# A change to a kernel

A Trainium2 kernel in raw Bass. Each change is traced through the code before it is run; then its result is given, and at the end why.

## The inputs

The reference program's inputs, by name, type and shape:

~~~text
x: float32 [32, 128, 128]
ctx_1024: float32 [32, 128, 128]
L0_attn_W_q: float32 [128, 128]
L0_attn_W_k: float32 [128, 128]
L0_attn_W_v: float32 [128, 128]
L0_attn_W_o: float32 [128, 128]
L0_attn_W_down_kv: float32 [128, 32]
L0_attn_W_up_k: float32 [32, 128]
L0_attn_W_up_v: float32 [32, 128]
L0_xattn_Wv: float32 [128, 128]
L0_xattn_bv: float32 [128]
L0_xattn_Wo: float32 [128, 128]
L0_xattn_bo: float32 [128]
L0_ffn_ln_g: float32 [128]
L0_ffn_ln_b: float32 [128]
L0_ffn_router_w: float32 [128, 8]
L0_ffn_eg: float32 [8, 128]
L0_ffn_eb: float32 [8, 128]
L0_ffn_W1: float32 [8, 128, 512]
L0_ffn_b1: float32 [8, 512]
L0_ffn_W2: float32 [8, 128, 512]
L0_ffn_b2: float32 [8, 512]
L0_ffn_Wo: float32 [8, 512, 128]
L0_ffn_bo: float32 [8, 128]
~~~

## The kernel

This version passes the check below. Parts that the changes do not touch are left out, as marked.

~~~python
from contextlib import ExitStack
import concourse.bass as bass
from concourse import mybir
F32 = mybir.dt.float32
I32 = mybir.dt.int32
U32 = mybir.dt.uint32
ALU = mybir.AluOpType
ACT = mybir.ActivationFunctionType
AX = mybir.AxisListType
P = 128
EPS = 1e-5
LAMBDA = 0.01
NEG = -3.0e38
def decoder_layer(nc, x, ctx_in, W_q, W_k, W_v, W_o, W_down, W_upk, W_upv, xWv, xbv, xWo, xbo,
                  ln_g, ln_b, router, eg, eb, W1, b1, W2, b2, Wo, bo, out):
    B, S, D = x.shape
    assert S == P and D == P
    H = 16
    HD = D // H
    DL = W_down.shape[1]
    HALF = H // 2
    E, _, HID = W1.shape
    CH = HID // P
    GH = 32 // HD
    GRP = H // GH
    SCALE = float(D) ** -0.5
    TILE = 2 * P
# ... lines 28 to 34 stand in the diff
    LATE = FULLS - FULL
    kind = [2] * (FULL + LATE - 2 * (E - 1)) + [2, 2, 1] * (E - 1)
    assert len(kind) == TILES and sum(kind) * P == 2 * N + (E - 1) * P
# ... lines 38 to 44 stand in the diff
    with ExitStack() as es:
        def sb(name, shape, dt=F32):
            return es.enter_context(nc.sbuf_tensor(name, shape, dt))
        def sem(name):
            return es.enter_context(nc.semaphore(name))
        xall = sb("xall", [P, B, D])
        call = sb("call", [P, B, D])
        xhat = sb("xhat", [P, B, RW])
# ... lines 53 to 55 left out
        ident = sb("ident", [P, P])
# ... lines 57 to 68 left out
        mhalf = sb("mhalf", [P, 4])
        eps_col = sb("eps_col", [P, 4])
# ... lines 71 to 102 left out
        top = sb("top", [P, B, E])
# ... lines 104 to 111 left out
        fill = sb("fill", [P, 2, RW])
        thr = sb("thr", [P, 2 * MAXT]); tile_no = sb("tile_no", [P, TILES])
        iota_i = sb("iota_i", [P, B + 2 + 2 * E + 2 * MAXT + TILES], I32)
        ps_s = es.enter_context(nc.psum_tensor("ps_s", [P, 2, 4, S], F32))
        ps_t = es.enter_context(nc.psum_tensor("ps_t", [P, 2, 512], F32))
        ps_a = es.enter_context(nc.psum_tensor("ps_a", [P, 512], F32))
        ps_m = es.enter_context(nc.psum_tensor("ps_m", [P, 3, 4, P], F32))
# ... lines 119 to 134 left out
        mixed = sem("mixed"); decayq = [sem(f"decayed{i}") for i in range(4)]
        sums_inv = sem("sums_inv"); attT_ready = sem("attT_ready"); projected = sem("projected")
        stat1 = sem("stat1"); mean1 = sem("mean1"); eps1 = sem("eps1"); rstd1 = sem("rstd1"); x1_ready = sem("x1_ready"); x1b_ready = sem("x1b_ready")
        c_trans = sem("c_trans"); cT_ready = sem("cT_ready"); vp_done = sem("vp_done"); vpT_ready = sem("vpT_ready")
        gram = sem("gram"); gm_ready = sem("gm_ready"); gmax_ready = sem("gmax_ready"); gexp = sem("gexp")
        ginv = sem("ginv"); gA_ready = sem("gA_ready")
        o_done = sem("o_done"); oT_ready = sem("oT_ready"); x_out = sem("x_out")
        stat2 = sem("stat2"); mean2 = sem("mean2"); eps2 = sem("eps2"); nm_ready = sem("nm_ready"); nm1_ready = sem("nm1_ready"); gained = sem("gained"); scaled = sem("scaled"); rstd2 = sem("rstd2"); x2_ready = sem("x2_ready")
        xc_ready = sem("xc_ready"); xf_ready = sem("xf_ready")
        stat4 = sem("stat4"); mean4 = sem("mean4"); eps4 = sem("eps4"); rstd4 = sem("rstd4"); xhat_ready = sem("xhat_ready")
        f_trans = sem("f_trans"); fT_ready = sem("fT_ready"); routed = sem("routed")
# ... lines 146 to 152 stand in the diff
        def ever(b):
            return 0 <= b < B
# ... lines 155 to 170 stand in the diff
        mine = sb("mine", [P, 2]); dest = sb("dest", [P, TILES, 2], U32)
        prt = sb("prt", [P, 3, PRM]); bot = sb("bot", [P, 3, D])
        xg = sb("xg", [P, 2, TILE])
        x2c = sb("x2c", [P, CH, TILE]); sil = sb("sil", [P, CH, TILE]); hid = sb("hid", [P, 2, CH, TILE])
        yt = sb("yt", [P, 2, 2, D])
        w_in = [sem("w_in0"), sem("w_in1")]; wo_in = [sem("wo_in0"), sem("wo_in1")]; s_in = [sem("s_in0"), sem("s_in1")]
        p_in = sem("p_in"); b_in = sem("b_in"); s_trans = sem("s_trans"); xg_ready = sem("xg_ready")
        up = sem("up"); biased = sem("biased"); clipped = sem("clipped"); silued = sem("silued")
        gated = sem("gated"); hid_ready = sem("hid_ready"); down = sem("down"); y_sum = sem("y_sum")
# ... lines 180 to 195 stand in the diff
        ps_x1 = [t[:, 2:4, :].rearrange("p a b -> p (a b)") for t in banks]
        def ps_y(n):
            return ps_m[:, 1 if n < MIXED else n % 2, 0:2, :].rearrange("p a b -> p (a b)")
# ... lines 199 to 205 left out
        def has(i, lag):
            return 0 <= i - lag < TILES
        with nc.Block() as block:
            @block.sync
            def _(sp):
# ... lines 211 to 219 left out
                sp.dma_start(gain_row[:, :], ln_g.rearrange("(a n) -> a n", a=1).to_broadcast([P, D])).then_inc(ld_p, 16)
                sp.dma_start(offset_row[:, :], ln_b.rearrange("(a n) -> a n", a=1).to_broadcast([P, D])).then_inc(ld_p, 16)
                sp.dma_start(router_w[:, :], router).then_inc(ld_p, 16)
                def spread_keys(b):
# ... lines 224 to 229 left out
                    before(sp, scored, 2 * (b - 3) + 2)
# ... lines 231 to 245 stand in the diff
                    if i + 2 == 0:
                        sp.wait_ge(scattered, 32 * EARLY)
                    if i + 2 == FULL:
                        sp.wait_ge(rt_tab, 4)
                        sp.wait_ge(scattered, 32 * B)
# ... lines 251 to 255 left out
                    if has(i, 0):
                        down_one = expert(i)
                    if has(i, -2):
# ... lines 259 to 264 stand in the diff
                    if has(i, -1):
# ... lines 266 to 269 left out
                        sp.dma_start(w1t[:, q, :], W1[up_one].rearrange("a d h -> (a d) h")).then_inc(w_in[q], 16)
# ... lines 271 to 283 stand in the diff
                sp.wait_ge(stored, 16 * B // 2)
            @block.gpsimd
            def _(pool):
                pool.memset(ident[:, :], 0.0).then_inc(cst, 1)
                pool.wait_ge(cst, 1)
                pool.affine_select(out=ident[:, :], in_=ident[:, :], compare_op=ALU.not_equal, fill=1.0,
                                   base=0, pattern=[[-1, P]], channel_multiplier=1).then_inc(cst, 1)
                pool.iota(setup[:, 7, :].bitcast(I32), pattern=[[-1, P]], base=0, channel_multiplier=1).then_inc(cst, 1)
                pool.memset(blkneg[:, :, :], 0.0).then_inc(cst, 1)
                pool.wait_ge(cst, 4)
                pool.affine_select(out=blkneg[:, :, :], in_=blkneg[:, :, :], compare_op=ALU.is_ge, fill=NEG,
                                   base=0, pattern=[[-HD, H], [0, HD]], channel_multiplier=1).then_inc(cst, 1)
                pool.wait_ge(cst, 5)
                pool.affine_select(out=blkneg[:, :, :], in_=blkneg[:, :, :], compare_op=ALU.is_ge, fill=NEG,
                                   base=HD - 1, pattern=[[HD, H], [0, HD]], channel_multiplier=-1).then_inc(cst, 1)
                pool.memset(mhalf[:, :], -0.5).then_inc(cst, 1)
                pool.memset(eps_col[:, :], EPS).then_inc(cst, 1)
                pool.memset(shift2[:, 0:1], EPS).then_inc(cst, 1)
                pool.memset(shift2[:, 1:2], EPS * EPS / (1.0 + EPS)).then_inc(cst, 1)
# ... lines 303 to 311 stand in the diff
                c = B + 2 + 2 * E
                pool.iota(iota_i[:, c:c + 2 * MAXT], pattern=[[P, 2 * MAXT]], base=0, channel_multiplier=0).then_inc(rcst, 1)
                pool.iota(iota_i[:, c + 2 * MAXT:c + 2 * MAXT + TILES], pattern=[[1, TILES]], base=0,
                          channel_multiplier=0).then_inc(rcst, 1)
                pool.wait_ge(rcst, 8)
                pool.affine_select(out=earlier[:, :], in_=ones[:, :], compare_op=ALU.is_ge, fill=0.0,
                                   base=-1, pattern=[[1, P]], channel_multiplier=-1).then_inc(rcst, 1)
# ... lines 319 to 324 stand in the diff
                pool.memset(line[:, :, :, 0:1], 0.0)
                pool.memset(line[:, 0, :, E + 1:E + 2], 2.0 * E * N)
                pool.memset(line[:, 1, :, E + 1:E + 2], float((E - 1) * N)).then_inc(line_ends, 1)
                pool.tensor_copy(cum[:, :], iota_i[:, B + 2 + E:B + 2 + 2 * E]).then_inc(rcst, 1)
                pool.tensor_copy(thr[:, :], iota_i[:, c:c + 2 * MAXT]).then_inc(rcst, 1)
                pool.tensor_copy(tile_no[:, :], iota_i[:, c + 2 * MAXT:c + 2 * MAXT + TILES]).then_inc(rcst, 1)
                pool.wait_ge(rcst, 16)
                def rstd1_of(b):
                    pool.wait_ge(mean1, b + 1)
                    before(pool, x1_ready, b)
                    pool.tensor_tensor(rs1[:, :], mv1[:, 1:2], eps_col[:, 0:1], ALU.add).then_inc(eps1, 1)
# ... lines 336 to 380 left out
                def count(b):
                    pool.wait_ge(ranked, b + 1)
                    pool.wait_ge(both_ready, b + 1)
                    pool.tensor_tensor(cum[:, :], cum[:, :], both[:, :], ALU.add).then_inc(cum_ready, 1)
                def place(b):
                    pool.wait_ge(row_ready, b + 1)
                    pool.tensor_copy(pos[:, b, :], row_f[:, b % 2, :]).then_inc(pos_ready, 1)
                def scatter(b):
                    if b == 0:
                        pool.wait_ge(filled, 16 * E)
                    if b == EARLY:
                        pool.wait_ge(scattered, 32 * EARLY)
# ... lines 393 to 401 stand in the diff
                    if has(i, -1):
                        n = i + 1
                        if n == 0:
                            pool.wait_ge(rt_tab, 1)
                            pool.wait_ge(ld_e, 16 * (3 + 2 * CH))
                        if n == FULL:
                            pool.wait_ge(rt_tab, 3)
# ... lines 409 to 412 left out
                        before(pool, y_sum, n - 2)
# ... lines 414 to 427 stand in the diff
                    if (i, place_) == (0, 2): place(B - 6); scatter(B - 6)
                    if (i, place_) == (1, 1): rstd1_of(B - 1)
                    if (i, place_) == (1, 2): rstd4_of(B - 3); biased_sum(B - 1)
                    if (i, place_) == (2, 0): rstd2_of(B - 2); count(B - 5)
                    if (i, place_) == (2, 2): router_rows(B - 2); place(B - 5); scatter(B - 5)
                    if (i, place_) == (3, 2): choices(B - 4); tag(B - 4)
                    if (i, place_) == (4, 2): rstd4_of(B - 2)
                    if (i, place_) == (5, 0): rstd2_of(B - 1); count(B - 4)
                    if (i, place_) == (5, 1): router_rows(B - 1)
                    if (i, place_) == (5, 2): place(B - 4); scatter(B - 4); choices(B - 3); tag(B - 3)
# ... lines 438 to 448 stand in the diff
                    if ever(s - 6): tag(s - 6)
# ... lines 450 to 458 left out
                    if s == -1:
                        pool.wait_ge(k_spread[0], 16)
# ... lines 461 to 466 stand in the diff
                            pool.dma_start(params[:, :, 1:2], eb.rearrange("e (p a) -> p e a", a=1)).then_inc(ld_e, 16)
# ... lines 468 to 472 left out
                        pool.dma_start(bo_rows[:, :, :],
                                       bo.rearrange("(a e) d -> a e d", a=1).to_broadcast([P, E, D])).then_inc(ld_e, 16)
# ... lines 475 to 486 stand in the diff
                pe.wait_ge(cst, 2)
                pe.wait_ge(su_v, 1)
                pe.transpose(m0a, setup[:, 0, :], ident[:, :]).then_inc(su_p, 1)
                pe.wait_ge(su_a, 1)
                pe.matmul(ps_m[0:DL, 0, 0, :], setup[:, 4, 0:DL], setup[:, 1, :], start=True, stop=True).then_inc(su_p, 1)
# ... lines 492 to 717 left out
                for s in range(first_step, B + 1):
# ... lines 719 to 742 left out
                    if ever(s - 1): mix_sums(s - 1)
# ... lines 744 to 758 stand in the diff
                    return act.activation(out, in_, ACT.Copy)
# ... lines 760 to 826 left out
                def exp_heads(b):
                    slot = 2 * (b % 2)
                    act.wait_ge(maxed0, b + 1)
                    for h in range(HALF):
                        done = act.activation(sc[:, slot, h, :], sc[:, slot, h, :], ACT.Exp, bias=rowmax[:, slot, h:h + 1])
# ... lines 832 to 840 left out
                def norm1(b):
# ... lines 842 to 845 left out
                    act.activation(x1[:, b % 2, :], m0a, ACT.Identity, bias=nm1[:, 0:1], scale=rs1[:, 0:1]).then_inc(x1_ready, 1)
                def norm4(b):
                    act.wait_ge(xf_ready, b + 1)
                    act.wait_ge(nm_ready, b + 1)
                    act.activation(xhat[:, b, 0:D], xf[:, b % 2, :], ACT.Identity, bias=nm4[:, 0:1],
                                   scale=rs4[:, 0:1]).then_inc(xhat_ready, 1)
                def copy_p(b, i):
                    act.wait_ge(p_trans[i], b + 1)
                    before(act, mixed, b)
                    copy(pT[:, i, :], ps_t[:, i % 2, :]).then_inc(pT_ready[i], 1)
                def gram_exp(b):
# ... lines 857 to 876 stand in the diff
                        before(act, silued, 2 * (i - 1) + c // 2 + 1)
                    w = P * kind[i]
                    act.activation(x2c[:, c, 0:w], ps_x2[c][:, 0:w], ACT.Identity,
                                   bias=prt[:, i % 3, 2 + CH + c:3 + CH + c]).then_inc(biased, 1)
                def silu(i, h):
                    act.wait_ge(clipped, 2 * i + h + 1)
                    before(act, gated, CH * (i - 1) + 2 * h + 2)
                    w = P * kind[i]
                    act.activation(sil[:, 2 * h:2 * h + 2, 0:w], x2c[:, 2 * h:2 * h + 2, 0:w], ACT.Silu).then_inc(silued, 1)
# ... lines 886 to 892 stand in the diff
                    if (i, place) == (1, 3): norm1(B - 1)
# ... lines 894 to 900 stand in the diff
                    if (i, place) == (6, 1): copy_f(B - 2)
# ... lines 902 to 910 stand in the diff
                    if has(i, 1):
                        silu(i - 1, 1)
# ... lines 913 to 929 stand in the diff
# ... lines 930 to 940 left out
# ... lines 941 to 952 stand in the diff
# ... lines 953 to 956 left out
                dve.tensor_copy(gm[:, :], setup[:, 7, :].bitcast(I32)).then_inc(su_v, 1)
# ... lines 958 to 960 left out
                dve.memset(pick[:, :].rearrange("p (r w) -> p r w", r=GRP)[:, :, 0:HD], 1.0).then_inc(picked, 1)
# ... lines 962 to 1029 left out
                def centred(b):
                    dve.wait_ge(mean2, b + 1)
                    if b == 0:
                        dve.wait_ge(ld_p, 16 * 5)
                        dve.tensor_scalar(gain_row[:, :], gain_row[:, :], (1.0 + EPS) ** -0.5, None, ALU.mult).then_inc(gained, 1)
                        dve.wait_ge(gained, 1)
                    before(dve, xf_ready, b - 1)
                    dve.scalar_tensor_tensor(out=xc[:, b % 2, :], in0=m2a, scalar=mv2[:, 0:1], in1=gain_row[:, :],
                                             op0=ALU.subtract, op1=ALU.mult).then_inc(xc_ready, 1)
                def norm2(b):
                    dve.wait_ge(rstd2, b + 1)
                    dve.tensor_scalar(xall[:, b, :], m2a, mv2[:, 0:1], rs2[:, 0:1],
                                      ALU.subtract, ALU.mult).then_inc(x2_ready, 1)
                def stats4(b):
                    dve.wait_ge(xf_ready, b + 1)
                    before(dve, mean4, b)
                    dve.bn_stats(st4[:, :], xf[:, b % 2, :]).then_inc(stat4, 1)
                def aggr4(b):
                    dve.wait_ge(stat4, b + 1)
                    before(dve, nm_ready, b)
                    dve.bn_aggr(mv4[:, :], st4[:, :]).then_inc(mean4, 1)
                def shift4(b):
                    dve.wait_ge(rstd4, b + 1)
                    before(dve, xhat_ready, b)
                    dve.scalar_tensor_tensor(out=nm4[:, :], in0=mv4[:, 0:1], scalar=-1.0, in1=rs4[:, :],
                                             op0=ALU.mult, op1=ALU.mult).then_inc(nm_ready, 1)
# ... lines 1056 to 1078 left out
                def row_of(b):
                    dve.wait_ge(rank_read, b + 1)
                    before(dve, pos_ready, b - 1)
                    dve.tensor_reduce(row_f[:, b % 2, :], rnk[:, b % 2, :, :], AX.X, ALU.add).then_inc(row_ready, 1)
                count = [0]
                def link(ins):
                    count[0] += 1
                    ins.then_inc(rt, 1)
                    dve.wait_ge(rt, count[0])
# ... lines 1088 to 1099 left out
                def early_experts():
# ... lines 1101 to 1104 left out
                    dve.tensor_copy(texp[:, 0:FULL], ecol[0:1, 0:FULL]).then_inc(rt_tab, 1)
                def early_steps():
                    link(dve.tensor_scalar(lowest[:, :], base[:, :], -float(TILE), None, ALU.mult))
                    link(dve.scalar_tensor_tensor(out=lowest[:, :], in0=iota_e[:, :], scalar=float(N), in1=lowest[:, :],
                                                  op0=ALU.mult, op1=ALU.add))
# ... lines 1110 to 1121 stand in the diff
                REST = TILES - FULL
                def late_counts():
                    dve.wait_ge(rt_cnt, 1)
                    dve.wait_ge(line_ends, 1)
# ... lines 1126 to 1155 left out
                def late_starts():
# ... lines 1157 to 1162 left out
                    link(dve.scalar_tensor_tensor(out=line[:, 0, 1, 1:E + 1], in0=lowest[:, :], scalar=float(P),
                                                  in1=row0[:, :], op0=ALU.mult, op1=ALU.add))
                def late_steps():
                    link(dve.tensor_tensor(rise[:, :, :, :], line[:, :, :, 1:E + 2], line[:, :, :, 0:E + 1], ALU.subtract))
# ... lines 1167 to 1190 stand in the diff
                    dve.tensor_scalar(two, two, 20.0, -20.0,
                                      ALU.min, ALU.max).then_inc(clipped, 1)
                def gate(i, h, par):
# ... lines 1194 to 1196 left out
                    for c in (2 * h, 2 * h + 1):
                        dve.scalar_tensor_tensor(out=hid[:, par, c, 0:w], in0=ps_x1[c][:, 0:w],
                                                 scalar=prt[:, i % 3, 2 + c:3 + c], in1=sil[:, c, 0:w], op0=ALU.add, op1=ALU.mult).then_inc(gated, 1)
# ... lines 1200 to 1202 left out
                def sum_y(i, par):
# ... lines 1204 to 1207 left out
                    dve.tensor_tensor(yt[:, par, 0:a, :], ps_y(i)[:, 0:a * D].rearrange("p (a d) -> p a d", a=a),
                                      bot[:, i % 3, :].unsqueeze(1).to_broadcast([P, a, D]), ALU.add).then_inc(y_sum, 1)
                    dve.wait_ge(y_sum, i + 1)
                    dve.tensor_scalar(yt[:, par, 0:a, :], yt[:, par, 0:a, :], 1e4, -1e4,
                                      ALU.min, ALU.max).then_inc(y_ready, 1)
                def take_rows(n):
# ... lines 1214 to 1216 left out
                    before(dve, up, CH * (n - 1))
# ... lines 1218 to 1242 stand in the diff
                    if (i, place) == (6, 3): own_rank(B - 3)
                    if (i, place) == (7, 1): row_of(B - 3); best(B - 2); best_index(B - 2); one_hot(B - 2); shift4(B - 1)
                    if (i, place) == (7, 4): own_rank(B - 2)
                    if (i, place) == (8, 1): row_of(B - 2)
# ... lines 1247 to 1253 stand in the diff
                    if (i, place) == (11, 3): late_starts()
# ... lines 1255 to 1275 left out
                for s in range(first_step, B):
# ... lines 1277 to 1280 left out
                    if ever(s - 4): aggr4(s - 4)
                    if ever(s - 2): gram_inv(s - 2)
# ... lines 1283 to 1288 stand in the diff
                    if ever(s + 2): decayed_scores(s + 2, 0)
# ... lines 1290 to 1303 left out
                    if s - 7 == EARLY: early_rows()
                    if ever(s + 2): decayed_scores(s + 2, 3)
                    if ever(s - 1) and s < B - 1: masked_gram(s - 1)
# ... lines 1307 to 1328 stand in the diff
        'L0_ffn_W2', 'L0_ffn_b2', 'L0_ffn_Wo', 'L0_ffn_bo']
_OUTS = [((32, 128, 128), 'float32')]
def kernel(**inputs):
# ... lines 1332 to 1346 left out
    got = tuple(r.results[0][f"out_{i}_dram"] for i in range(len(_OUTS)))
    return got[0]
~~~

## The check

Each version is built for the chip and then run in the instruction-level simulator with its race detector on. The run must end, and the outputs must be finite and agree with the reference within bounds. A version can fail by a data race, a semaphore race, a deadlock, NaN or inf, wrong values, a read of memory that it has not written, or a refusal by the build. The simulator fills memory that was never written with NaN and refuses most reads of bytes that still belong to an earlier tile.

## Change 1, to the kernel above

~~~diff
--- before.py
+++ after.py
@@ -28,7 +28,7 @@
     N = B * S
     TILES = 2 * N // TILE + E - 1
     MAXT = N // TILE
-    RW = D + 2
+    RW = D + 4
     EARLY = B - 9
     FULL = (2 * P * EARLY - E * (TILE - 1)) // TILE
     FULLS = 2 * N // TILE
@@ -38,7 +38,7 @@
     entry = [(0 if kind[n] == 2 else FULLS) + kind[:n].count(kind[n]) for n in range(TILES)]
     PRM = 2 + 2 * CH
     xs_dram = nc.dram_tensor("expert_in", [E * N, RW], F32)
-    ys_dram = nc.dram_tensor("expert_out", [2 * N + TILE, D], F32)
+    ys_dram = nc.dram_tensor("token_sum", [N + TILE, D], F32)
     KIMG_H = HD * GH * S + S
     KIMG = H * KIMG_H
     kimg = nc.dram_tensor("key_image", [2, KIMG], F32)
@@ -146,7 +146,7 @@
         top_ready = sem("top_ready"); logits_read = sem("logits_read"); oh_ready = sem("oh_ready")
         both_ready = sem("both_ready"); ranked = sem("ranked"); cum_ready = sem("cum_ready")
         rank_read = sem("rank_read"); row_ready = sem("row_ready"); pos_ready = sem("pos_ready"); tagged = sem("tagged")
-        line_ends = sem("line_ends"); eps5 = sem("eps5"); picked = sem("picked")
+        line_ends = sem("line_ends"); row_nos = sem("row_nos"); eps5 = sem("eps5"); picked = sem("picked")
         def before(eng, s, v):
             if v > 0:
                 eng.wait_ge(s, v)
@@ -155,16 +155,17 @@
         def upto(eng, s, b):
             before(eng, s, min(b, B - 1) + 1)
         first_step = -2
-        gate1 = sb("gate1", [P, B]); gate2 = sb("gate2", [P, B])
+        gsum2 = sb("gsum2", [P, 4]); weight = sb("weight", [P, TILES, 2])
+        no_row = sb("no_row", [P, 2, 2]); spare = sb("spare", [P, 2, 2]); no_row_i = sb("no_row_i", [P, 2, 2], I32); shared = sb("shared", [P, TILES])
         cnt = sb("cnt", [P, E]); need = sb("need", [P, E, 2 * MAXT])
         ntiles = sb("ntiles", [P, E]); used = sb("used", [P, E]); tile_end = sb("tile_end", [P, E]); base = sb("base", [P, E])
         lowest = sb("lowest", [P, E])
         halved = sb("halved", [P, 2, E]); over = sb("over", [P, E]); row0 = sb("row0", [P, E])
         fbase = sb("fbase", [P, E + 1]); hbase = sb("hbase", [P, E + 1])
         line = sb("line", [P, 2, 2, E + 2]); rise = sb("rise", [P, 2, 2, E + 1])
-        begun = sb("begun", [P, TILES, E + 1]); work = sb("work", [1, 2, TILES, E + 1])
+        begun = sb("begun", [P, TILES, E + 1]); work = sb("work", [P, 2, TILES, E + 1])
         ecol = sb("ecol", [P, TILES]); texp = sb("texp", [1, TILES], I32)
-        srow_f = sb("srow_f", [1, 2, TILES]); srow = sb("srow", [1, TILES], I32)
+        srow_f = sb("srow_f", [P, 2, TILES]); srow = sb("srow", [1, TILES], I32)
         rt = sem("rt"); rt_gap = sem("rt_gap"); rt_exp = sem("rt_exp"); rt_cnt = sem("rt_cnt"); rt_tab = sem("rt_tab")
         w1t = sb("w1t", [P, 2, HID]); w2t = sb("w2t", [P, 2, HID]); wot = sb("wot", [P, 2, CH, D])
         xst = sb("xst", [P, 2, 2, RW])
@@ -180,16 +181,12 @@
         y_ready = sem("y_ready"); y_out = sem("y_out")
         own = sem("own"); aimed = sem("aimed")
         LOADS = [(0, 2), (2, 2)] + [(t, 4) for t in range(4, B, 4)]
-        g12 = sb("g12", [P, 2, B, D])
         st5 = sb("st5", [P, B, 6]); mv5 = sb("mv5", [P, B, 2]); rs5 = sb("rs5", [P, B]); nm5 = sb("nm5", [P, B])
         got = [sem(f"got{i}") for i in range(len(LOADS))]; stored = sem("stored")
-        gates_ready = sem("gates_ready"); spread = sem("spread"); summed = sem("summed")
+        weighed = sem("weighed"); weighed0 = sem("weighed0"); y_gated = sem("y_gated")
+        kept = sem("kept"); dumped = sem("dumped"); gate_exp = sem("gate_exp"); gate_ready = sem("gate_ready")
         stat5 = sem("stat5"); mean5 = sem("mean5"); rstd5 = sem("rstd5")
         nm5_ready = sem("nm5_ready"); fin_ready = sem("fin_ready")
-        diag = [call[:, :, :], xhat[:, :, 0:D]]
-        def sum_bank(t):
-            return (ps_s[:, 0, 0, :], ps_s[:, 1, 0, :], ps_t[:, 0, 0:D], ps_t[:, 1, 0:D], ps_a[:, 0:D],
-                    ps_m[:, 0, 0, :], ps_m[:, 1, 0, :], ps_m[:, 2, 0, :])[t % 8]
         MIXED = 8
         banks = [ps_s[:, 0], ps_s[:, 1]] + [ps_t[:, k, :].rearrange("p (a b) -> p a b", a=4) for k in (1, 0)]
         ps_x2 = [t[:, 0:2, :].rearrange("p a b -> p (a b)") for t in banks]
@@ -231,15 +228,24 @@
                     sp.dma_start(kbd[:, b % 3, :, :].rearrange("p j s -> p (j s)"),
                                  bass.AP(img.tensor, img.offset, [[GH * KIMG_H, P // 32], [GH * S, 32], [1, GH * S]])
                                  ).then_inc(k_spread[b % 2], 16)
+                def keep(b):
+                    if b == EARLY:
+                        sp.wait_ge(kept, 16 * EARLY)
+                    sp.wait_ge(x2_ready, b + 1)
+                    sp.dma_start(ys_dram[0:N, :].rearrange("(p b) d -> p b d", p=P)[:, b, :], xall[:, b, :]).then_inc(kept, 16)
                 sp.wait_ge(k_clear, 32)
                 for b in range(B):
                     spread_keys(b)
+                    if ever(b - 5):
+                        keep(b - 5)
                     if b == 1:
                         sp.dma_start(call[:, 0:4, :], ctx_in[0:4].rearrange("b s d -> s b d")).then_inc(ld_c, 16)
                     if b % 4 == 2 and b + 2 < B:
                         n = b + 2
                         sp.dma_start(xall[:, n:n + 4, :], x[n:n + 4].rearrange("b s d -> s b d")).then_inc(ld_x, 16)
                         sp.dma_start(call[:, n:n + 4, :], ctx_in[n:n + 4].rearrange("b s d -> s b d")).then_inc(ld_c, 16)
+                for b in range(B - 5, B - 3):
+                    keep(b)
                 def expert(n):
                     return bass.ds(sp.value_load(texp[0:1, entry[n]:entry[n] + 1], min_val=0, max_val=E - 1), 1)
                 def step(i, par):
@@ -259,6 +265,7 @@
                         n = i + 2
                         before(sp, s_trans, n - 1)
                         before(sp, aimed, n - 1)
+                        before(sp, weighed, n - 1)
                         sp.dma_start(xst[:, par, 0:kind[n], :],
                                      xs_dram[bass.ds(first, P * kind[n]), :].rearrange("(p a) d -> p a d", a=kind[n])
                                      ).then_inc(s_in[par], 16)
@@ -271,13 +278,18 @@
                     if has(i, 0):
                         before(sp, down, CH * (i - 1))
                         sp.dma_start(wot[:, par, :, :], Wo[down_one].rearrange("a (c p) d -> (a p) c d", c=CH)).then_inc(wo_in[par], 16)
+                    if i == 1:
+                        keep(B - 3)
+                    if i == 5:
+                        keep(B - 2)
+                    if i == 8:
+                        keep(B - 1)
                 sp.wait_ge(rt_tab, 2)
                 tiles(step, -2, TILES - 1)
                 sp.wait_ge(y_out, outs(TILES))
                 for i, (t, n) in enumerate(LOADS):
-                    sp.dma_start(g12[:, :, t:t + n, :],
-                                 ys_dram[0:2 * N, :].rearrange("(k p b) d -> p k b d", k=2, p=P)[:, :, t:t + n, :]
-                                 ).then_inc(got[i], 16)
+                    sp.dma_start(xall[:, t:t + n, :],
+                                 ys_dram[0:N, :].rearrange("(p b) d -> p b d", p=P)[:, t:t + n, :]).then_inc(got[i], 16)
                 for t in range(0, B, 2):
                     sp.wait_ge(fin_ready, t + 2)
                     sp.dma_start(out[t:t + 2].rearrange("b s d -> s b d"), xall[:, t:t + 2, :]).then_inc(stored, 16)
@@ -303,9 +315,9 @@
                 pool.wait_ge(cst, 10)
                 pool.memset(ones[:, :], 1.0).then_inc(rcst, 1)
                 pool.memset(fill[:, :, :], 0.0).then_inc(rcst, 1)
-                pool.iota(iota_i[:, 0:B], pattern=[[1, B]], base=N, channel_multiplier=B).then_inc(rcst, 1)
+                pool.iota(iota_i[:, 0:B], pattern=[[1, B]], base=0, channel_multiplier=B).then_inc(rcst, 1)
                 c = B
-                pool.iota(iota_i[:, c:c + 2], pattern=[[1, 2]], base=2 * N, channel_multiplier=2).then_inc(rcst, 1)
+                pool.iota(iota_i[:, c:c + 2], pattern=[[1, 2]], base=N, channel_multiplier=2).then_inc(rcst, 1)
                 pool.iota(iota_i[:, c + 2:c + 2 + E], pattern=[[1, E]], base=0, channel_multiplier=0).then_inc(rcst, 1)
                 pool.iota(iota_i[:, c + 2 + E:c + 2 + 2 * E], pattern=[[N // P, E]], base=0,
                           channel_multiplier=0).then_inc(rcst, 1)
@@ -319,6 +331,12 @@
                 pool.tensor_copy(xhat[:, :, D], iota_i[:, 0:B]).then_inc(rcst, 1)
                 pool.tensor_copy(fill[:, :, D], iota_i[:, B:B + 2]).then_inc(rcst, 1)
                 pool.memset(fill[:, :, D + 1], -1.0).then_inc(rcst, 1)
+                pool.iota(no_row_i[:, 0, :], pattern=[[1, 2]], base=N, channel_multiplier=1).then_inc(row_nos, 1)
+                pool.iota(no_row_i[:, 1, :], pattern=[[1, 2]], base=N, channel_multiplier=2).then_inc(row_nos, 1)
+                pool.wait_ge(row_nos, 2)
+                pool.tensor_copy(spare[:, :, :], no_row_i[:, :, :]).then_inc(row_nos, 1)
+                pool.wait_ge(row_nos, 3)
+                pool.tensor_scalar(no_row[:, :, :], spare[:, :, :], -float(N), None, ALU.add).then_inc(row_nos, 1)
                 pool.tensor_copy(iota_e[:, :], iota_i[:, B + 2:B + 2 + E]).then_inc(rcst, 1)
                 pool.memset(fbase[:, 0:1], 0.0)
                 pool.memset(hbase[:, 0:1], 0.0)
@@ -393,9 +411,14 @@
                     pool.wait_ge(pos_ready, b + 1)
                     pool.wait_ge(xhat_ready, b + 1)
                     pool.wait_ge(tagged, b + 1)
+                    pool.wait_ge(gate_ready, b + 1)
                     for k in range(2):
                         pool.indirect_dma_start(xs_dram[:, :], bass.IndirectOffsetOnAxis(ap=pos[:, b, k:k + 1], axis=0),
                                                 xhat[:, b, :], None).then_inc(scattered, 16)
+                def weigh(n):
+                    a = kind[n]
+                    pool.wait_ge(weighed0, n + 1)
+                    pool.tensor_tensor(weight[:, n, 0:a], weight[:, n, 0:a], xst[:, n % 2, 0:a, D + 3], ALU.mult).then_inc(weighed, 1)
                 def expert_step(i):
                     par = i % 2
                     beside(i, 0)
@@ -414,14 +437,21 @@
                         pool.tensor_copy(bot[:, n % 3, :],
                                          bo_rows[:, bass.ds(e, 1), :].rearrange("p a n -> p (a n)")).then_inc(b_in, 1)
                     beside(i, 1)
+                    if has(i, -1):
+                        weigh(i + 1)
                     if has(i, 2):
                         n = i - 2
-                        pool.wait_ge(y_ready, n + 1)
+                        pool.wait_ge(y_gated, n + 1)
                         pool.wait_ge(aimed, n + 1)
+                        if n == 0:
+                            pool.wait_ge(dumped, 16)
+                            pool.wait_ge(kept, 16 * EARLY)
+                        if n == FULL:
+                            pool.wait_ge(kept, 16 * B)
                         before(pool, y_out, outs(n))
                         for a in range(kind[n]):
                             pool.indirect_dma_start(ys_dram[:, :], bass.IndirectOffsetOnAxis(ap=dest[:, n, a:a + 1], axis=0),
-                                                    yt[:, par, a, :], None).then_inc(y_out, 16)
+                                                    yt[:, par, a, :], None, compute_op=ALU.add).then_inc(y_out, 16)
                     beside(i, 2)
                 def beside(i, place_):
                     if (i, place_) == (0, 1): rstd4_of(B - 4); choices(B - 5); tag(B - 5)
@@ -438,11 +468,12 @@
                     if (i, place_) == (6, 1): rstd4_of(B - 1)
                     if (i, place_) == (6, 2): count(B - 3)
                     if (i, place_) == (7, 1): choices(B - 2); tag(B - 2); place(B - 3)
-                    if (i, place_) == (7, 2): scatter(B - 3); count(B - 2)
+                    if (i, place_) == (7, 2): count(B - 2)
                     if (i, place_) == (8, 1): choices(B - 1); tag(B - 1); place(B - 2)
-                    if (i, place_) == (8, 2): scatter(B - 2)
                     if (i, place_) == (9, 0): count(B - 1)
-                    if (i, place_) == (9, 2): place(B - 1); scatter(B - 1)
+                    if (i, place_) == (9, 1): scatter(B - 3)
+                    if (i, place_) == (9, 2): place(B - 1); scatter(B - 2)
+                    if (i, place_) == (10, 2): scatter(B - 1)
                 for s in range(first_step, B + 1):
                     if s == B: expert_step(-1)
                     if ever(s - 7): place(s - 7)
@@ -461,6 +492,7 @@
                         for e in range(E):
                             pool.dma_start(xs_dram[e * N:e * N + TILE, :].rearrange("(p a) d -> p a d", a=2),
                                            fill[:, :, :]).then_inc(filled, 16)
+                        pool.dma_start(ys_dram[N:N + TILE, :].rearrange("(p a) d -> p a d", a=2), fill[:, :, 0:D]).then_inc(dumped, 16)
                     if s == 0:
                         with nc.allow_non_contiguous_dma(reason="parameters of one element per partition, once"):
                             pool.dma_start(params[:, :, 0:1], eg.rearrange("e (p a) -> p e a", a=1)).then_inc(ld_e, 16)
@@ -475,12 +507,12 @@
                 for i in range(TILES + 2):
                     expert_step(i)
                 pool.wait_ge(y_out, outs(TILES))
-                for u in range(B // 2):
-                    two = slice(2 * u, 2 * u + 2)
-                    pool.wait_ge(mean5, 2 * u + 2)
-                    pool.tensor_tensor(rs5[:, two], mv5[:, two, 1], eps_col[:, 0:2], ALU.add).then_inc(eps5, 1)
+                for u in range(B // 4):
+                    four = slice(4 * u, 4 * u + 4)
+                    pool.wait_ge(mean5, 4 * u + 4)
+                    pool.tensor_tensor(rs5[:, four], mv5[:, four, 1], eps_col[:, 0:4], ALU.add).then_inc(eps5, 1)
                     pool.wait_ge(eps5, u + 1)
-                    pool.tensor_tensor(rs5[:, two], rs5[:, two], mhalf[:, 0:2], ALU.pow).then_inc(rstd5, 1)
+                    pool.tensor_tensor(rs5[:, four], rs5[:, four], mhalf[:, 0:4], ALU.pow).then_inc(rstd5, 1)
             @block.tensor
             def _(pe):
                 pe.wait_ge(ld_k, 16 * 5)
@@ -744,15 +776,6 @@
                     if ever(s): trans_p(s, 0)
                 for i in range(TILES + 1):
                     expert_step(i)
-                pe.wait_ge(y_sum, TILES)
-                pe.wait_ge(spread, 1)
-                for i, (t0, n) in enumerate(LOADS):
-                    pe.wait_ge(got[i], 16)
-                    for t in range(t0, t0 + n):
-                        before(pe, fin_ready, t - 7)
-                        pe.matmul(sum_bank(t), ident[:, :], xall[:, t, :], start=True, stop=False)
-                        pe.matmul(sum_bank(t), diag[0][:, t, :], g12[:, 0, t, :], start=False, stop=False)
-                        pe.matmul(sum_bank(t), diag[1][:, t, :], g12[:, 1, t, :], start=False, stop=True).then_inc(summed, 1)
             @block.scalar
             def _(act):
                 def copy(out, in_):
@@ -857,20 +880,17 @@
                     act.wait_ge(gmax_ready, b + 1)
                     before(act, gA_ready, b)
                     act.activation(gex[:, :], gm[:, :], ACT.Exp, bias=gmax[:, 0:1], accum_out=gsum[:, 0:1]).then_inc(gexp, 1)
-                def diagonals(k):
-                    if k == 0:
-                        act.wait_ge(gates_ready, 1)
-                        act.wait_ge(scattered, 32 * B)
-                        act.wait_ge(gram, B)
-                        act.wait_ge(c_trans, B)
-                    for m in range(3 * k, min(3 * k + 3, 2 * B)):
-                        done = act.activation(diag[m % 2][:, m // 2, :], ident[:, :], ACT.Copy,
-                                              scale=(gate1, gate2)[m % 2][:, m // 2:m // 2 + 1])
-                        if m == 2 * B - 1:
-                            done.then_inc(spread, 1)
-                def gate_exp():
-                    act.wait_ge(rt_gap, 1)
-                    act.activation(gate2[:, :], gate1[:, :], ACT.Exp).then_inc(rt_exp, 1)
+                def gates(b):
+                    act.wait_ge(top_ready, b + 1)
+                    before(act, gate_ready, b - 3)
+                    act.activation(xhat[:, b, D + 2:D + 4], top[:, b, 0:2], ACT.Exp, scale=-1.0, bias=top[:, b, 1:2],
+                                   accum_out=gsum2[:, b % 4:b % 4 + 1]).then_inc(gate_exp, 1)
+                def gate_rows(i):
+                    act.wait_ge(y_ready, i + 1)
+                    act.wait_ge(weighed, i + 1)
+                    for a in range(kind[i]):
+                        done = act.activation(yt[:, i % 2, a, :], yt[:, i % 2, a, :], ACT.Copy, scale=weight[:, i, a:a + 1])
+                    done.then_inc(y_gated, 1)
                 def bias(i, c, par):
                     act.wait_ge(up, CH * i + c + 1)
                     if c % 2 == 0:
@@ -886,7 +906,7 @@
                 def beside(i, place):
                     if (i, place) == (0, 1): norm4(B - 5); copy_f(B - 5); copy_c(B - 2)
                     if (i, place) == (0, 2): copy_vp(B - 2)
-                    if (i, place) == (0, 3): gram_exp(B - 2)
+                    if (i, place) == (0, 3): gram_exp(B - 2); gates(B - 5)
                     if (i, place) == (0, 4): second_weights(B - 2)
                     if (i, place) == (1, 1): norm4(B - 4)
                     if (i, place) == (1, 2): copy_o(B - 2)
@@ -894,7 +914,7 @@
                     if (i, place) == (2, 1): copy_f(B - 4); copy_c(B - 1)
                     if (i, place) == (2, 2): copy_vp(B - 1)
                     if (i, place) == (3, 1): norm4(B - 3)
-                    if (i, place) == (3, 2): gram_exp(B - 1)
+                    if (i, place) == (3, 2): gram_exp(B - 1); gates(B - 4)
                     if (i, place) == (3, 4): second_weights(B - 1)
                     if (i, place) == (4, 1): copy_o(B - 1)
                     if (i, place) == (5, 1): copy_f(B - 3)
@@ -902,9 +922,10 @@
                     if (i, place) == (6, 2): norm4(B - 2)
                     if (i, place) == (7, 1): copy_f(B - 1)
                     if (i, place) == (8, 1): norm4(B - 1)
+                    if (i, place) == (8, 4): gates(B - 3); gates(B - 2)
+                    if (i, place) == (9, 1): gates(B - 1)
                 def expert_step(i):
                     par = i % 2
-                    if i == 11: gate_exp()
                     if has(i, 0):
                         act.wait_ge(p_in, i + 1)
                         bias(i, 0, par)
@@ -913,17 +934,18 @@
                     beside(i, 1)
                     if has(i, 0):
                         bias(i, 1, par)
-                        if i >= FULL:
-                            diagonals(i - FULL)
                         beside(i, 2)
                         bias(i, 2, par)
                         silu(i, 0)
                         beside(i, 3)
                         bias(i, 3, par)
                         beside(i, 4)
+                    if has(i, 2):
+                        gate_rows(i - 2)
                 for s in range(first_step, B + 2):
                     if ever(s - 4): copy_vp(s - 4)
                     if ever(s - 7): norm4(s - 7)
+                    if ever(s - 7): gates(s - 7)
                     if ever(s - 4): gram_exp(s - 4)
                     if ever(s + 1): copy_k(s + 1)
                     if ever(s + 1): copy_q(s + 1)
@@ -941,12 +963,11 @@
                     if ever(s - 1): copy_p(s - 1, 0)
                     if ever(s - 1): copy_p(s - 1, 1)
                     if s == -1: other_weights()
-                for i in range(TILES + 1):
+                for i in range(TILES + 2):
                     expert_step(i)
                 for t in range(B):
-                    act.wait_ge(nm5_ready, t // 2 + 1)
-                    act.wait_ge(summed, t + 1)
-                    act.activation(xall[:, t, :], sum_bank(t), ACT.Identity, bias=nm5[:, t:t + 1],
+                    act.wait_ge(nm5_ready, t // 4 + 1)
+                    act.activation(xall[:, t, :], xall[:, t, :], ACT.Identity, bias=nm5[:, t:t + 1],
                                    scale=rs5[:, t:t + 1]).then_inc(fin_ready, 1)
             @block.vector
             def _(dve):
@@ -1110,12 +1131,12 @@
                     link(dve.tensor_tensor(cnt[:, 1:E], lowest[:, 1:E], lowest[:, 0:E - 1], ALU.subtract))
                     link(dve.tensor_copy(cnt[:, 0:1], lowest[:, 0:1]))
                 def early_rows():
-                    link(dve.tensor_tensor(work[:, 0, 0:FULL, 0:E], begun[0:1, 0:FULL, 0:E],
+                    link(dve.tensor_tensor(work[0:1, 0, 0:FULL, 0:E], begun[0:1, 0:FULL, 0:E],
                                            cnt[0:1, :].unsqueeze(1).to_broadcast([1, FULL, E]), ALU.mult))
-                    link(dve.tensor_reduce(srow_f[:, 0, 0:FULL], work[:, 0, 0:FULL, 0:E], AX.X, ALU.add))
-                    link(dve.scalar_tensor_tensor(out=srow_f[:, 0, 0:FULL], in0=tile_no[0:1, 0:FULL], scalar=float(TILE),
-                                                  in1=srow_f[:, 0, 0:FULL], op0=ALU.mult, op1=ALU.add))
-                    dve.tensor_copy(srow[:, 0:FULL], srow_f[:, 0, 0:FULL]).then_inc(rt_tab, 1)
+                    link(dve.tensor_reduce(srow_f[0:1, 0, 0:FULL], work[0:1, 0, 0:FULL, 0:E], AX.X, ALU.add))
+                    link(dve.scalar_tensor_tensor(out=srow_f[0:1, 0, 0:FULL], in0=tile_no[0:1, 0:FULL], scalar=float(TILE),
+                                                  in1=srow_f[0:1, 0, 0:FULL], op0=ALU.mult, op1=ALU.add))
+                    dve.tensor_copy(srow[:, 0:FULL], srow_f[0:1, 0, 0:FULL]).then_inc(rt_tab, 1)
                     link(dve.tensor_scalar(used[:, :], base[:, :], -1.0, float(FULL), ALU.mult, ALU.add))
                     link(dve.scalar_tensor_tensor(out=used[:, :], in0=used[:, :], scalar=0.0, in1=ntiles[:, :],
                                                   op0=ALU.max, op1=ALU.min))
@@ -1167,24 +1188,20 @@
                     for k, some in ((0, slice(0, LATE)), (1, slice(LATE, REST))):
                         n = some.stop - some.start
                         link(dve.tensor_tensor(work[:, :, some, :],
-                                               begun[0:1, some, :].unsqueeze(1).to_broadcast([1, 2, n, E + 1]),
-                                               rise[0:1, :, k, :].unsqueeze(2).to_broadcast([1, 2, n, E + 1]), ALU.mult))
+                                               begun[:, some, :].unsqueeze(1).to_broadcast([P, 2, n, E + 1]),
+                                               rise[:, :, k, :].unsqueeze(2).to_broadcast([P, 2, n, E + 1]), ALU.mult))
                 def late_rows():
                     link(dve.tensor_reduce(srow_f[:, :, 0:REST], work[:, :, 0:REST, :], AX.X, ALU.add))
-                    link(dve.scalar_tensor_tensor(out=srow_f[:, 0, 0:LATE], in0=tile_no[0:1, 0:LATE], scalar=float(TILE),
+                    link(dve.scalar_tensor_tensor(out=srow_f[:, 0, 0:LATE], in0=tile_no[:, 0:LATE], scalar=float(TILE),
                                                   in1=srow_f[:, 0, 0:LATE], op0=ALU.mult, op1=ALU.add))
-                    link(dve.scalar_tensor_tensor(out=srow_f[:, 0, LATE:REST], in0=tile_no[0:1, 0:E - 1], scalar=float(P),
+                    link(dve.scalar_tensor_tensor(out=srow_f[:, 0, LATE:REST], in0=tile_no[:, 0:E - 1], scalar=float(P),
                                                   in1=srow_f[:, 0, LATE:REST], op0=ALU.mult, op1=ALU.add))
-                    dve.tensor_tensor(srow[:, FULL:TILES], srow_f[:, 0, 0:REST], srow_f[:, 1, 0:REST],
+                    link(dve.tensor_tensor(shared[:, FULL:TILES], srow_f[:, 0, 0:REST], srow_f[:, 1, 0:REST], ALU.subtract))
+                    dve.tensor_tensor(srow[:, FULL:TILES], srow_f[0:1, 0, 0:REST], srow_f[0:1, 1, 0:REST],
                                       ALU.min).then_inc(rt_tab, 1)
-                def gates_gap():
-                    dve.wait_ge(top_ready, B)
-                    dve.tensor_tensor(gate1[:, :], top[:, :, 1], top[:, :, 0], ALU.subtract).then_inc(rt_gap, 1)
-                def gates():
-                    dve.wait_ge(rt_exp, 1)
-                    link(dve.tensor_scalar(gate1[:, :], gate2[:, :], 1.0, None, ALU.add))
-                    link(dve.reciprocal(gate1[:, :], gate1[:, :]))
-                    dve.tensor_tensor(gate2[:, :], gate2[:, :], gate1[:, :], ALU.mult).then_inc(gates_ready, 1)
+                def gate_inv(b):
+                    dve.wait_ge(gate_exp, b + 1)
+                    dve.reciprocal(xhat[:, b, D + 3:D + 4], gsum2[:, b % 4:b % 4 + 1]).then_inc(gate_ready, 1)
                 def clip(i, h):
                     dve.wait_ge(biased, CH * i + 2 * h + 2)
                     two = x2c[:, 2 * h:2 * h + 2, 0:P * kind[i]]
@@ -1218,25 +1235,32 @@
                     a = kind[n]
                     dve.tensor_scalar(xg[:, par, 0:a * P], ps_x(n)[:, 0:a * P], prt[:, n % 3, 0:1], prt[:, n % 3, 1:2],
                                       ALU.mult, ALU.add).then_inc(xg_ready, 1)
+                    dve.scalar_tensor_tensor(out=weight[:, n, 0:a], in0=xst[:, par, 0:a, D + 1], scalar=ecol[:, entry[n]:entry[n] + 1],
+                                             in1=xst[:, par, 0:a, D + 2], op0=ALU.is_equal, op1=ALU.max).then_inc(weighed0, 1)
+                    if n < FULL:
+                        dve.tensor_copy(dest[:, n, :], xst[:, par, :, D]).then_inc(aimed, 1)
+                        return
+                    if n == FULL:
+                        dve.wait_ge(row_nos, 4)
                     before(dve, aimed, n)
-                    dve.tensor_scalar(mine[:, 0:a], xst[:, par, 0:a, D + 1], ecol[:, entry[n]:entry[n] + 1], -float(N),
-                                      ALU.is_equal, ALU.mult).then_inc(own, 1)
-                    dve.wait_ge(own, n + 1)
-                    dve.tensor_tensor(dest[:, n, 0:a], mine[:, 0:a], xst[:, par, 0:a, D], ALU.add).then_inc(aimed, 1)
+                    dve.scalar_tensor_tensor(out=mine[:, 0:a], in0=no_row[:, a - 1, 0:a], scalar=shared[:, entry[n]:entry[n] + 1],
+                                             in1=spare[:, a - 1, 0:a], op0=ALU.is_lt, op1=ALU.mult).then_inc(own, 1)
+                    dve.wait_ge(own, n - FULL + 1)
+                    dve.tensor_tensor(dest[:, n, 0:a], mine[:, 0:a], xst[:, par, 0:a, D], ALU.max).then_inc(aimed, 1)
                 def beside(i, place):
-                    if (i, place) == (0, 1): row_of(B - 6); stats4(B - 4); aggr4(B - 4)
+                    if (i, place) == (0, 1): row_of(B - 6); gate_inv(B - 6); stats4(B - 4); aggr4(B - 4)
                     if (i, place) == (0, 3): masked_gram(B - 2); best(B - 5); gram_max(B - 2); best_index(B - 5); one_hot(B - 5)
                     if (i, place) == (0, 4): shift4(B - 4); gram_inv(B - 2)
                     if (i, place) == (1, 1): stats1(B - 1); aggr1(B - 1); stats4(B - 3); aggr4(B - 3)
                     if (i, place) == (1, 3): shift1(B - 1)
                     if (i, place) == (2, 1): stats2(B - 2); aggr2(B - 2); own_rank(B - 5)
                     if (i, place) == (2, 3): centred(B - 2); norm2(B - 2)
-                    if (i, place) == (2, 4): row_of(B - 5); shift4(B - 3)
+                    if (i, place) == (2, 4): row_of(B - 5); gate_inv(B - 5); shift4(B - 3)
                     if (i, place) == (3, 2): masked_gram(B - 1); best(B - 4); gram_max(B - 1); best_index(B - 4); one_hot(B - 4)
                     if (i, place) == (3, 4): gram_inv(B - 1)
                     if (i, place) == (4, 1): stats4(B - 2); aggr4(B - 2)
                     if (i, place) == (4, 4): stats2(B - 1); aggr2(B - 1); own_rank(B - 4)
-                    if (i, place) == (5, 1): centred(B - 1); norm2(B - 1); row_of(B - 4)
+                    if (i, place) == (5, 1): centred(B - 1); norm2(B - 1); row_of(B - 4); gate_inv(B - 4)
                     if (i, place) == (5, 3): shift4(B - 2)
                     if (i, place) == (5, 4): best(B - 3); best_index(B - 3); one_hot(B - 3)
                     if (i, place) == (6, 1): stats4(B - 1); aggr4(B - 1)
@@ -1247,7 +1271,8 @@
                     if (i, place) == (8, 2): best(B - 1); best_index(B - 1); one_hot(B - 1)
                     if (i, place) == (9, 1): own_rank(B - 1)
                     if (i, place) == (9, 2): row_of(B - 1)
-                    if (i, place) == (9, 5): gates_gap()
+                    if (i, place) == (9, 3): gate_inv(B - 3); gate_inv(B - 2)
+                    if (i, place) == (9, 5): gate_inv(B - 1)
                     if (i, place) == (10, 1): late_counts()
                     if (i, place) == (10, 5): late_tiles()
                     if (i, place) == (11, 1): late_experts()
@@ -1283,6 +1308,7 @@
                     if ever(s + 1): decayed_scores(s + 1, 2)
                     if ever(s - 1): stats1(s - 1)
                     if ever(s - 6): row_of(s - 6)
+                    if ever(s - 6): gate_inv(s - 6)
                     if ever(s - 1): aggr1(s - 1)
                     if ever(s + 1): row_max(s + 1, 1)
                     if ever(s - 4): shift4(s - 4)
@@ -1307,22 +1333,21 @@
                     if ever(s - 4) and s < B - 1: best(s - 4)
                 for i in range(TILES + 2):
                     expert_step(i)
-                    if i == 12: gates()
                 def last_stats(t):
-                    dve.wait_ge(summed, t + 1)
-                    dve.bn_stats(st5[:, t, :], sum_bank(t)).then_inc(stat5, 1)
+                    dve.wait_ge(got[0 if t < 2 else 1 if t < 4 else t // 4 + 1], 16)
+                    dve.bn_stats(st5[:, t, :], xall[:, t, :]).then_inc(stat5, 1)
                 def last_aggr(t):
                     dve.wait_ge(stat5, t + 1)
                     dve.bn_aggr(mv5[:, t, :], st5[:, t, :]).then_inc(mean5, 1)
                 def last_shift(u):
-                    two = slice(2 * u, 2 * u + 2)
+                    four = slice(4 * u, 4 * u + 4)
                     dve.wait_ge(rstd5, u + 1)
-                    dve.scalar_tensor_tensor(out=nm5[:, two], in0=mv5[:, two, 0], scalar=-1.0, in1=rs5[:, two],
+                    dve.scalar_tensor_tensor(out=nm5[:, four], in0=mv5[:, four, 0], scalar=-1.0, in1=rs5[:, four],
                                              op0=ALU.mult, op1=ALU.mult).then_inc(nm5_ready, 1)
-                for t in range(B + 4):
+                for t in range(B + 8):
                     if ever(t): last_stats(t)
                     if ever(t - 1): last_aggr(t - 1)
-                    if t % 2 == 1 and ever(t - 4): last_shift((t - 4) // 2)
+                    if t % 4 == 3 and ever(t - 7): last_shift((t - 7) // 4)
 _INS = ['x', 'ctx_1024', 'L0_attn_W_q', 'L0_attn_W_k', 'L0_attn_W_v', 'L0_attn_W_o', 'L0_attn_W_down_kv',
         'L0_attn_W_up_k', 'L0_attn_W_up_v', 'L0_xattn_Wv', 'L0_xattn_bv', 'L0_xattn_Wo', 'L0_xattn_bo',
         'L0_ffn_ln_g', 'L0_ffn_ln_b', 'L0_ffn_router_w', 'L0_ffn_eg', 'L0_ffn_eb', 'L0_ffn_W1', 'L0_ffn_b1',
~~~

### Trace

1. Hunks in order.
- `RW` becomes D+4, which widens `xhat`, `fill`, `xst` and `xs_dram`. `ys_dram` becomes `token_sum`, [N+TILE, D].
- Semaphore `row_nos` is new. So are `gsum2`, `weight`, `no_row`, `spare`, `no_row_i` and `shared`. `work` and `srow_f` go from 1 to P partitions.
- `g12`, `diag`, `sum_bank` and their semaphores go. `weighed0`, `weighed`, `y_gated`, `kept`, `dumped`, `gate_exp` and `gate_ready` come.
- Sync: `keep(b)` stores x2 rows into `ys_dram`; `xst` reload also waits `weighed`; final loads go into `xall`.
- Pool: iota bases, `no_row`/`spare`, `weigh`, accumulating scatter, later `scatter` places, final statistics by four.
- Tensor: closing matmuls removed. Scalar: `gates`, `gate_rows`; final normalisation in place.
- Vector: late rows on all partitions, `shared`, `gate_inv`, `take_rows` with weight and new `dest`, final loop.

2. Sizes. With B=32 and E=8: N=4096, EARLY=23, FULL=(5888-2040)//256=15, FULLS=32, TILES=39, LATE=17. `kind` has 18+21=39 entries. `g12` released 32 KiB per partition. `work` and `srow_f` already reserved their bytes on every partition, and the other growth is below 2 KiB, so space is no issue.

3. Gate arithmetic. `gates` writes exp(-top[0:2]+top[1]), that is e=exp(t1-t0) into column D+2 and 1 into D+3, with sum 1+e in `gsum2`. `gate_inv` waits `gate_exp` b+1, then overwrites D+3 with 1/(1+e). `weight` is max(is_equal, D+2) times D+3: 1/(1+e) for the first choice, e/(1+e) for the second, since e<=1. Fill rows hold tag -1, 0 and 0, giving weight 0. Slot b%4 of `gsum2` is reused after `gate_ready` reaches b-3, meaning `gate_inv(b-4)` ended. The values hold.

4. Can `gate_inv(s-6)` hang Vector, since Scalar runs `gates(s-7)` at its own step s? Vector step s needs Scalar step s+1. Before it, the same Vector step runs `gram_inv(s-2)`, which needs `gram_exp(s-2)`, issued by Scalar in step s+2 after `gates(s-5)`. Scalar has therefore already passed `gates(s-6)`. `gates` itself waits `top_ready` from `best(s-4)`, several Vector steps back. At the tail, `gates(B-6)` falls in Scalar step B+1, and Vector (0,1) consumes it. `gates(B-5)` at (0,3) comes after `gram_exp(B-2)`, whose `gram_max` follows `best(B-5)`. `gates(B-3)`, `gates(B-2)` at (8,4) and `gates(B-1)` at (9,1) precede Vector (9,3) and (9,5). No cycle.

5. Scatter of `xhat`. `pool.wait_ge(gate_ready, b + 1)` covers D+2 and D+3. D+1 is covered by `tagged`, and 0:D by `xhat_ready`. Pool (2,2) `scatter(B-5)` waits for Vector (2,4), where `row_of(B-5)` already had to run. `scatter(B-1)` at (10,2) follows `gate_inv(B-1)` at (9,5). Sync needs 32*B scatter counts only for tile 15, at its step 13. That closes.

6. Base rows in `ys_dram`. `keep(b)` writes rows p*B+b after `x2_ready`; token numbers are iota base 0, multiplier B, plus b, so they match. Sync waits `kept` 16*23 before it issues keep 23, so Pool's first `kept` wait cannot be met by later increments. Pool waits all 16*B before tile FULL. Early tiles hold only blocks below EARLY, so later keeps touch other rows. `dumped` covers rows N to N+255 with zeros.
   Does `keep` stall key spreading? `norm2(B-3)` must be in the main loop, which ends at s=B-1, so block b-5 is normalised at about Vector step b-3. Key b+1 is needed by `decayed_scores(s+2)` at step b-1. There is slack. The tail keeps at steps 1, 5 and 8 wait for Vector's main loop, (2,3) and (5,1).

7. Accumulation. The Trainium skill's DMA page says indices in one accumulating DMA must be unique and an accumulate beside another access of the same bytes loses data. Different experts may share a token; `before(pool, y_out, outs(n))` stands before each tile's scatter, so tiles are serial, provided `outs(n)` (not printed) counts all earlier ones as its other uses imply. The DMAs for a=0 and a=1 of one tile hold rows of one expert, hence distinct tokens.

8. Repeated rows. A late tile starts at min(natural, clamped). `shared` = natural-clamped is the number of leading rows done before. For kind 2, `no_row` is 2p+j, matching "(p a)"; for kind 1 it is p. If below `shared`, `mine`=N+row, and `max` with a token number below N selects the spare row. A non-shifted tile has a negative or zero `shared`, so `mine`=0 and `max` keeps D. A wholly unused tile has a huge `shared`, so every row goes to spare. The largest spare is N+255, in bounds. `row_nos` 4 is waited at n==FULL; `own` counts n-FULL+1. The clamp computation is in lines left out.

9. Partition widening. `line` ends are memset on all partitions, `rise` and the parts of `lowest` shown are whole-tile operations, and `ecol` was already a per-partition operand. `shared` is linked through `rt`, and `late_rows` must precede tile 15 on Vector, since Sync waits `rt_tab` 4 before that load. The writes to `begun` for late tiles are left out.

10. New Pool wait. `weigh(i+1)` at Pool step i waits `weighed0` from `take_rows(i+1)`. Pool's parameters for i+1 are issued earlier in the same step, so `take_rows` has its `prt`. What Pool delays is `beside(i,2)`: `rstd4_of(B-2)` at (4,2) serves Vector (5,3); `choices(B-4)` at (3,2) serves (4,4); `count(B-3)` at (6,2) serves (7,4). All are a step later on Vector. At step -1, called at s==B before the rest of that step, Pool waits `take_rows(0)`. Its Vector call is in lines left out, so a cycle there can be neither shown nor excluded.

11. Slot reuse. Sync reloads `xst` for n after `weighed`, `aimed` and `s_trans` reach n-1, which covers the Pool read. `gate_rows(i-2)` ends Scalar step i after `y_ready` and `weighed`; two activations with one increment on the last rely on ScalarE's FIFO queue, stated by the skill's PSUM page, and `exp_heads` chains the same way. Pool scatters after `y_gated`. Scalar's loop now runs TILES+2 trips, so tile 38 is gated at i=40. `has(40,1)` is false.

12. Final part. `got` index: t=0,1 gives 0; 2,3 gives 1; 4 gives 2; 31 gives 8, which matches `LOADS`. `last_shift` runs at t=7 (u=0) to t=35 (u=7); Pool needs `mean5` 4u+4, and at t=7 aggregates through 6 are issued. `eps_col` and `mhalf` are 4 wide. Scalar overwrites `xall` in place after `nm5_ready`, hence after the statistics read. The loads follow all `y_out`, which follows all `kept`, so the old `xall` reads are over.

13. Weighing. Every printed producer and consumer pairs up. The riskiest access is the accumulating scatter, closed by `before(pool, y_out, outs(n))`, the `kept` waits and the spare rows. The residual risk is a hang through `weigh(0)` against hidden Vector order, with wrong values from the hidden clamp second. The forecast is a pass.

Verdict before the run: it passes the check (chance of passing: 70 in 100).

### Result

The version passed the check.

## Why change 1 passed

A near version deadlocked:

~~~text
DeadlockException: Deadlock detected!
simulate(): machine quiescent with 9 timeline(s) still parked — deadlock:
  Core 0: DVE waits for ACT, ACT waits for DVE.
  Core 0: DVE is stuck at I-17015 (TensorScalarPtr, kernel.py:1208): biased (Sem217) is 37 and must be >= 38. ACT I-13318 (Activation, kernel.py:899) would add 1, but comes 1 instruction after I-13316, where ACT is stuck; 118 more instructions would add to it.
  Core 0: ACT is stuck at I-13316 (Activation, kernel.py:886): gate_ready (Sem244) is 29 and must be >= 30. DVE I-17023 (Reciprocal, kernel.py:1204) would add 1, but comes 5 instructions after I-17015, where DVE is stuck; 2 more instructions would add to it.
[cut]
~~~

From that version to this one:

~~~diff
--- before.py
+++ after.py
@@ -156,5 +156,5 @@
             before(eng, s, min(b, B - 1) + 1)
         first_step = -2
-        gsum2 = sb("gsum2", [P, 2]); weight = sb("weight", [P, TILES, 2])
+        gsum2 = sb("gsum2", [P, 4]); weight = sb("weight", [P, TILES, 2])
         no_row = sb("no_row", [P, 2, 2]); spare = sb("spare", [P, 2, 2]); no_row_i = sb("no_row_i", [P, 2, 2], I32); shared = sb("shared", [P, TILES])
         cnt = sb("cnt", [P, E]); need = sb("need", [P, E, 2 * MAXT])
@@ -883,7 +883,7 @@
                 def gates(b):
                     act.wait_ge(top_ready, b + 1)
-                    before(act, gate_ready, b - 1)
+                    before(act, gate_ready, b - 3)
                     act.activation(xhat[:, b, D + 2:D + 4], top[:, b, 0:2], ACT.Exp, scale=-1.0, bias=top[:, b, 1:2],
-                                   accum_out=gsum2[:, b % 2:b % 2 + 1]).then_inc(gate_exp, 1)
+                                   accum_out=gsum2[:, b % 4:b % 4 + 1]).then_inc(gate_exp, 1)
                 def gate_rows(i):
                     act.wait_ge(y_ready, i + 1)
@@ -1202,5 +1202,5 @@
                 def gate_inv(b):
                     dve.wait_ge(gate_exp, b + 1)
-                    dve.reciprocal(xhat[:, b, D + 3:D + 4], gsum2[:, b % 2:b % 2 + 1]).then_inc(gate_ready, 1)
+                    dve.reciprocal(xhat[:, b, D + 3:D + 4], gsum2[:, b % 4:b % 4 + 1]).then_inc(gate_ready, 1)
                 def clip(i, h):
                     dve.wait_ge(biased, CH * i + 2 * h + 2)
~~~

The tightest place is the end of the tail, where Scalar and Vector wait on each other. Scalar runs `gates(B - 1)` at (9, 1), before `bias(i, 1, par)` of tile 9. Vector reaches `gate_inv(B - 3); gate_inv(B - 2)` only at (9, 3), after the first clip of that tile.

The line that keeps it right is `before(act, gate_ready, b - 3)`, with four columns in `gsum2`. For b=31 it asks for 28, which `gate_inv(27)` gives at (2, 4), `gate_inv(B - 5)`. It still protects the reused column: 31%4 and 27%4 are both 3.

The near version had two columns and `before(act, gate_ready, b - 1)`. For b=31 that asks for 30, the increment of `gate_inv(29)`. The message shows ACT at I-13316 with `gate_ready` 29 of 30, and DVE at I-17015 needing `biased` 38, which with CH=4 is 4*9+2, `clip(9, 0)`. The missing `biased` is one instruction after I-13316 and the missing Reciprocal five after I-17015. The rule comes from the code and message: an in-order queue parked on a wait cannot issue a later increment.

On a chip. No chip run of this version is shown, and a pass in the simulator leaves that open.

The trace in hindsight. The forecast was right. Steps 3 and 4 carry it, but only in part. Step 3 tested the column reuse: "`gate_inv(b-4)` ended" is correct. Step 4 tested whether `gates` precede `gate_inv`, and closed with "No cycle" without asking whether the `gate_ready` wait of `gates(B-1)` at (9,1) needs a `gate_inv` behind `clip(9, 0)`. It needs 28, already given at (2,4). 

The rank in step 13 placed the residual risk at `weigh(0)`; the pass settles that doubt of step 10, and the doubts over unseen clamp and `begun` lines in steps 8 and 9, for the simulator only. Step 6 guessed the Vector step of `norm2`.

To carry over. When a small ring is shared by two in-order engines, take each reuse wait in the unrolled tail, find where the releasing increment stands, and check that nothing before it waits for an instruction behind the reuse wait. Test both directions, since the ring depth sets how far back the release lies.
